# A change to a kernel

A Trainium2 kernel in raw Bass. Each change is traced through the code before it is run; then its result is given, and at the end why.

## The inputs

From the reference program:

~~~python
kernel_name = 'mk_xattn_ffn_d1_seqx_r4_236a9b'
_drawn_inputs = setup_inputs
def setup_inputs(seed: int=0):
    np.random.seed(seed)
    _w = jnp.asarray
    def _rec_inputs():
        import jax
        import jax.numpy as jnp
        _rk = jax.random.key(seed)
        x = -0.0002928 + 1 * jax.random.normal(jax.random.fold_in(_rk, 1), (2, 1024, 256), jnp.float32)
        _lenS = 1024 - jax.random.randint(jax.random.fold_in(_rk, 7), (2,), 0, max(1, 1024 // 4) + 1, jnp.int32)
        _lenS2 = 154 - jax.random.randint(jax.random.fold_in(_rk, 8), (2,), 0, max(1, 154 // 4) + 1, jnp.int32)
        _ctx_1024P = jax.random.normal(jax.random.fold_in(_rk, 11), (2, 16, 256), jnp.float32)
        _ctx_1024c = jax.random.dirichlet(jax.random.fold_in(_rk, 511), 0.3 * jnp.ones((16,), jnp.float32), (2, 154))
        _ctx_1024t = jnp.einsum('bsk,bkd->bsd', _ctx_1024c, _ctx_1024P)
        _ctx_1024t = _ctx_1024t * jax.lax.rsqrt(jnp.mean(jnp.square(_ctx_1024t)) + 1e-12) * 0.953939
        ctx_1024 = 0.000227908 + 0.99994 * (_ctx_1024t + 0.3 * jax.random.normal(jax.random.fold_in(_rk, 611), (2, 154, 256), jnp.float32))
        return (x, ctx_1024)
    x, ctx_1024 = _rec_inputs()
    def _L0_xattn_setup():
        import jax, jax.numpy as jnp
        import numpy as np
        HEADS = 16
        key = jax.random.key(seed)
        ks = jax.random.split(key, 6)
        b, n, m, dim = (2, 512, 128, 256)
        s = dim ** (-0.5)
        return {'x': jax.random.normal(ks[0], (b, n, dim), jnp.float32), 'mem': jax.random.normal(ks[1], (b, m, dim), jnp.float32), 'Wq': jax.random.normal(ks[2], (dim, dim), jnp.float32) * s, 'Wkv': jax.random.normal(ks[3], (dim, 2 * dim), jnp.float32) * s, 'Wout': jax.random.normal(ks[4], (dim, dim), jnp.float32) * s, 'bout': jnp.zeros((dim,), jnp.float32)}
    _L0_xattn_all = _L0_xattn_setup()
    _L0_xattn_in = {k: v for k, v in _L0_xattn_all.items() if k in ('Wq', 'Wkv', 'Wout', 'bout')}
    del _L0_xattn_all
    def _L0_ffn_setup():
        import jax, jax.numpy as jnp
        import numpy as np
        key = jax.random.key(seed)
        k0, k1, k2, k3 = jax.random.split(key, 4)
        B, S, D, F, E = (8, 512, 256, 512, 8)
        x = jax.random.normal(k0, (B, S, D), dtype=jnp.float32)
        Wg = jax.random.normal(k1, (D, E), dtype=jnp.float32) * 0.02
        W1 = jax.random.normal(k2, (E, D, F), dtype=jnp.float32) * 0.02
        W2 = jax.random.normal(k3, (E, F, D), dtype=jnp.float32) * 0.02
        return {'x': x, 'Wg': Wg, 'W1': W1, 'W2': W2}
    _L0_ffn_all = _L0_ffn_setup()
    _L0_ffn_in = {k: v for k, v in _L0_ffn_all.items() if k in ('Wg', 'W1', 'W2')}
    del _L0_ffn_all
    return {'x': x, 'ctx_1024': ctx_1024, 'L0_xattn_Wq': _L0_xattn_in['Wq'], 'L0_xattn_Wkv': _L0_xattn_in['Wkv'], 'L0_xattn_Wout': _L0_xattn_in['Wout'], 'L0_xattn_bout': _L0_xattn_in['bout'], 'L0_ffn_Wg': _L0_ffn_in['Wg'], 'L0_ffn_W1': _L0_ffn_in['W1'], 'L0_ffn_W2': _L0_ffn_in['W2']}
def setup_inputs(seed=0):
    import zlib
    import numpy as np
    out = dict(_drawn_inputs(seed))
    spreads = {'L0_xattn_bout': (0.0, 0.1)}
    factors = {'L0_ffn_Wg': 4.095, 'L0_ffn_W1': 3.907, 'L0_ffn_W2': 3.83}
    for name, (base, spread) in spreads.items():
        noise = np.random.default_rng([zlib.crc32(name.encode()), seed]).standard_normal(out[name].shape)
        drawn = base * np.exp(spread * noise) if base else spread * noise
        out[name] = jnp.asarray(drawn.astype(out[name].dtype))
    for name, factor in factors.items():
        out[name] = (out[name] * factor).astype(out[name].dtype)
    return out
~~~

## The kernel

This version passes the check below. Parts that the changes do not touch are left out, as marked.

~~~python
from contextlib import ExitStack
import concourse.bass as bass
from concourse import mybir
F32 = mybir.dt.float32
BF16 = mybir.dt.bfloat16
I32 = mybir.dt.int32
U32 = mybir.dt.uint32
U16 = mybir.dt.uint16
ALU = mybir.AluOpType
ACT = mybir.ActivationFunctionType
AX = mybir.AxisListType
P = 128
NB = 2
S = 1024
M = 154
D = 256
KT = D // P
H = 16
HD = D // H
NG = 4
GH = H // NG
J = M + S
JT = -(-J // P)
JP = JT * P
QT = S // P
T = NB * S
TT = T // P
E = 8
F = 512
FT = F // P
CAP = T // E
NS = (T + E * (P - 1)) // P + 1
SCALE = float(HD) ** -0.5
# ... lines 34 to 40 left out
SCALE_CUTS = 4
# ... lines 42 to 44 left out
NST = 3
# ... lines 46 to 48 left out
KROWS = NPROD * HD
SROWS = KROWS + 2
VC = 32
# ... lines 52 to 55 left out
STEP_TILES = [[0], [5, 6], [4, 7], [3, 8, 9], [1], [2]]
assert sorted(sum(STEP_TILES, [])) == list(range(JT))
STEPS = []
for _tiles in STEP_TILES:
    _col = first_query(_tiles[0]) if len(_tiles) == 1 else 0
    STEPS.append([])
    for _t in _tiles:
        STEPS[-1].append((_t, first_query(_t), _col))
        _col += S - first_query(_t)
    assert _col <= S
NSTEP = len(STEPS)
assert NSTEP * GH % NST == 0
# ... lines 68 to 75 left out
assert NPIECE % 2 == 0
def split_at_bank(c0, c1):
    out = []
    while c0 < c1:
        c = min(c1, (c0 // 512 + 1) * 512)
        out.append((c0, c))
        c0 = c
    return out
def halves(pieces):
    cut = min(range(1, len(pieces)), key=lambda i: abs(sum(p[2] - p[1] for p in pieces[:i]) - sum(p[2] - p[1] for p in pieces[i:])))
    return pieces[:cut], pieces[cut:]
# ... lines 87 to 92 stand in the diff
        def sb(name, shape, dt=F32):
            return es.enter_context(nc.sbuf_tensor(name, shape, dt))
        def sem(name):
            return es.enter_context(nc.semaphore(name))
        xe = sb("xe", [P, TT, D + E])
        xres = xe[:, :, 0:D]
        lx = xe[:, :, D:]
        wts = sb("wts", [P, E * KT * F + E * FT * D])
        w1_sb = wts[:, 0:E * KT * F]
        w2_sb = wts[:, E * KT * F:]
        VN = NB * JT * D
        v_all = wts[:, E * KT * F + E * FT * D - VN:].rearrange("p (b t n) -> p b t n", b=NB, t=JT)
# ... lines 105 to 109 left out
        c0 = GH * QT * 3
# ... lines 111 to 114 left out
        shiftT = piece_f[0:2 * GH, c0:c0 + S // 2].bitcast(BF16)
        mid = sb("mid", [P, NB * NG * S])
        xcT = mid[:, 0:NB * KT * JP].rearrange("p (b k n) -> p b k n", b=NB, k=KT)
        pk = mid[:, 0:NB * KT * S].rearrange("p (b k n) -> p b k n", b=NB, k=KT)
        raw = mid[:, NB * KT * S:NB * KT * S + S]
        den = mid[:, NB * KT * S + S:NB * KT * S + 2 * S]
        xn2a = mid[:, NB * KT * S + 2 * S:NB * KT * S + 2 * S + QT * D].rearrange("p (t n) -> p t n", t=QT)
        c0 = NB * KT * JP
# ... lines 123 to 131 left out
        lxT = mid[:, c0:c0 + S // 4]
        c0 += S // 4
# ... lines 134 to 139 left out
        q_st = [sb(f"q_st{i}", [SROWS, GH, S], BF16) for i in range(2)]
        k_st = [sb(f"k_st{i}", [SROWS, GH, JP], BF16) for i in range(2)]
        v_st = [sb(f"v_st{i}", [P, JT, GH, VC]) for i in range(2)]
        flat_t = sb("pbuf", [P, TT * XW])
        flat = flat_t[:, :]
        pbuf = flat[:, 0:2 * GH * S].rearrange("p (a h n) -> p a h n", a=2, h=GH)
# ... lines 146 to 149 left out
        c0 = WK0 + NB * 2 * D
        wq_sb = flat[:, c0:c0 + KT * D].rearrange("p (k n) -> p k n", k=KT)
        c0 += KT * D
        wkv_sb = flat[:, c0:c0 + KT * 2 * D].rearrange("p (k n) -> p k n", k=KT)
        c0 += KT * 2 * D
        rem = flat[:, c0:c0 + NREM * 512].rearrange("p (a n) -> p a n", a=NREM)
        wout_sb = sb("wout_sb", [P, KT, D + E])
        wg_sb = sb("wg_sb", [P, KT, E])
        ident = sb("ident", [P, P])
        ident_b = sb("ident_b", [P, P], BF16)
        tri = sb("tri", [P, P], BF16)
        heads = sb("heads", [P, P])
        same_e = sb("same_e", [P, P], BF16)
        prev_e = sb("prev_e", [P, P], BF16)
# ... lines 164 to 169 stand in the diff
        frow = sb("frow", [P, 4])
        stats = sb("stats", [P, TT, 6])
        mv = sb("mv", [P, TT, 2])
        ve = sb("ve", [P, TT])
        rstd = sb("rstd", [P, TT])
        nt1 = sb("nt1", [P, TT])
        shift2 = sb("shift2", [P, TT])
        sums_t = sb("sums_t", [P, GH * S // P])
        recs_t = sb("recs_t", [P, GH * S // P])
# ... lines 179 to 184 left out
        ps = es.enter_context(nc.psum_tensor("ps", [P, 4096], F32))
        def bank(i):
            return ps[:, 512 * i:512 * i + 512]
        st_ps = [ps[:, 1024 * i:1024 * i + 1024] for i in range(NST)]
        o_ps = ps[:, 1024 * NST:1024 * NST + 1024]
# ... lines 190 to 209 left out
        st_made = sem("st_made")
# ... lines 211 to 221 left out
        mid_done = sem("mid_done")
        low_done = sem("low_done")
        vcopy_done = sem("vcopy_done")
        sq_done = sem("sq_done")
        ones_made = sem("ones_made")
        norm_done = sem("norm_done")
        bound_done = sem("bound_done")
        over_done = sem("over_done")
        flag_done = sem("flag_done")
# ... lines 231 to 236 stand in the diff
        mask_done = sem("mask_done")
        pv_done = sem("pv_done")
        w1_in = sem("w1_in")
        w2_in = sem("w2_in")
        raw_done = sem("raw_done")
        packed = sem("packed")
        sums_out = sem("sums_out")
        sums_in = sem("sums_in")
        recs_done = sem("recs_done")
# ... lines 246 to 302 left out
        def jobs_of(b):
            q = [[("q", b, m, n0, 512) for n0 in range(0, S, 512)] for m in range(KT)]
            k = [[("k", b, m, a, z - a) for (a, z) in ((0, M), (M, M + 512), (M + 512, J))] for m in range(KT)]
            v = [("v", b, t) for t in range(0, JT, 2)]
            flip = [[("t", b, q4, c) for c in range(KT)] for q4 in range(2)]
            return q, k, v, flip
        q0, k0, v0, flip0 = jobs_of(0)
        q1, k1, v1, flip1 = jobs_of(1)
        JOBS = ([("c", 0), ("c", 1), k0[0][0], k0[1][0]] + flip0[0] + [k1[0][0], k1[1][0],
                q0[0][0], v0[0], k0[0][1], ("s", 0), ("w", 0)] + flip0[1]
                + [v0[1], q0[0][1], k0[0][2], q0[1][0], k0[1][1], v0[2], q0[1][1], ("g", 0), k0[1][2], v0[3]] + flip1[0]
# ... lines 314 to 319 left out
        def flipped(b, end):
            q4s = min(end - M - 1, S - 1) // 512 + 1 if end > M else 0
# ... lines 322 to 329 left out
        def n2_col(i):
            kind, b, m, n0, w = JOBS[QK[i]]
            return b * PER_B + m * PER_HALF + (n0 // 512 if kind == "q" else S // 512 + (n0 + 512 - M) // 512)
        assert sorted(n2_col(i) for i in range(len(QK))) == list(range(len(QK)))
# ... lines 334 to 336 left out
        def work(n):
            a = mid[:, work_at[0]:work_at[0] + n]
            work_at[0] += n
            assert work_at[0] <= NB * NG * S
# ... lines 341 to 352 left out
        HC = GH * HD
# ... lines 354 to 357 left out
        route = [[v_st[i][:, :, :, :].rearrange("p t h c -> p (t h c)"), 0] for i in range(2)]
        route.append([flat[:, 2 * QT * D:2 * QT * D + JT * GH * VC], 0])
        def rwork(i, n):
            buf, at = route[i]
            route[i][1] += n
            assert route[i][1] <= JT * GH * VC
# ... lines 364 to 427 left out
        c0 = 2 * 5 * HC
# ... lines 429 to 431 left out
        def _(sp):
# ... lines 433 to 439 left out
            sp.dma_start(wkv_sb[:, :, 0:D], wkv[:, :, 0:D]).then_inc(wk_in, 16)
            rows(n, 2 * n, x_in[1])
            sp.dma_start(wq_sb[:, :, :], Wq.rearrange("(k p) n -> p k n", p=P)).then_inc(wq_in, 16)
            sp.dma_start(wkv_sb[:, :, D:], wkv[:, :, D:]).then_inc(wv_in, 16)
# ... lines 444 to 450 left out
            for i in range(2):
                sp.dma_start(k_st[i][KROWS:SROWS, :, :].rearrange("p h n -> p (h n)").rearrange("p (a n) -> p a n", n=P),
                             ones_b[0:SROWS - KROWS, None, :].broadcast_to([SROWS - KROWS, GH * JP // P, P])).then_inc(ones_rows, 16)
                sp.dma_start(q_st[i][KROWS:SROWS, :, :].rearrange("p h n -> p (h n)").rearrange("p (a n) -> p a n", n=P),
                             zeros_b[0:SROWS - KROWS, None, :].broadcast_to([SROWS - KROWS, GH * S // P, P])).then_inc(ones_rows, 16)
            def store_pieces(i0, i1):
                for i in range(i0, i1):
                    kind, b, m, n0, w = JOBS[QK[i]]
                    sp.wait_ge(mid_done, i + 1)
                    sp.wait_ge(low_done, i + 1)
                    dst = (qd if kind == "q" else kd)[b, m, :, :, n0:n0 + w]
                    sp.dma_start(dst.rearrange("c p n -> p c n"), piece[:, i % NPIECES, :, 0:w]).then_inc(qk_out[i % NPIECES], 16)
            def stage(pa, b, m, products=range(NPROD)):
                for c in products:
                    for st, src, part, w in ((q_st, qd, QPART, S), (k_st, kd, KPART, J)):
                        sp.dma_start(st[pa][c:KROWS:NPROD, :, 0:w],
                                     src[bass.ds(b, 1), bass.ds(m, 1), part[c], GH * HD * pa:GH * HD * (pa + 1), :]
                                     .rearrange("b m (r d) n -> d (b m r) n", d=HD)).then_inc(qk_in[pa], 16)
# ... lines 469 to 486 left out
            def shift_rows(pa, g0):
                sp.wait_ge(flag_done, g0 // (2 * KT) + 1)
                fl = sp.value_load(flag[0:1, bass.ds(g0 // (2 * KT), 1)], min_val=0, max_val=1)
                with sp.If(fl > 0):
                    sp.wait_ge(shT_ask[pa], g0 // 2 + 1)
                    for r in range(GH):
                        sp.dma_start(q_st[pa][KROWS:SROWS, r, :], shiftT[2 * r:2 * r + 2, :]).then_inc(sh_in[pa], 16)
            def sums_away(g):
                sp.wait_ge(raw_done, g + 1)
                sp.dma_start(sums_d[g], raw[HD:P:VC, :]).then_inc(sums_out, 16)
            def pack(g):
                b, k, pa = g // NG, g % NG // 2, g % 2
                for r in range(GH):
                    at = GH * HD * pa + HD * r
                    sp.dma_start(pk[at:at + HD, b, k, :], raw[VC * r:VC * r + HD, :]).then_inc(packed, 16)
            def sums_back(g):
                sp.wait_ge(sums_out, 16 * (g + 1))
                sp.dma_start(sums_t[:, :], sums_d[g].rearrange("r (a n) -> (r a) n", n=GH * S // P)).then_inc(sums_in, 16)
            def spread(g):
                pa = g % 2
                sp.wait_ge(recs_done, g + 1)
                sp.dma_start(recs_d[g].rearrange("r (a n) -> (r a) n", n=GH * S // P), recs_t[:, :]).then_inc(recs_out, 16)
# ... lines 509 to 511 left out
                for r in range(GH):
                    at = GH * HD * pa + HD * r
                    sp.dma_start(den[at:at + HD, :], recs_d[g, r, :].partition_broadcast(HD)).then_inc(den_in, 16)
# ... lines 515 to 517 left out
            for g in range(2 * NG - 1):
# ... lines 519 to 521 left out
                if g + 2 < 2 * NG:
                    stage(g % 2, (g + 2) // NG, (g + 2) % NG // 2, range(0, NPROD // 2))
                sums_back(g)
                pack(g)
                if g + 2 < 2 * NG:
                    stage(g % 2, (g + 2) // NG, (g + 2) % NG // 2, range(NPROD // 2, NPROD))
# ... lines 528 to 534 left out
            sp.wait_ge(v_in, 2 * NG)
# ... lines 536 to 551 left out
        def _(pool):
# ... lines 553 to 560 left out
            nc.gpsimd.iota(icol, pattern=[[1, P]], base=0, channel_multiplier=0).then_inc(iota_made, 1)
            nc.gpsimd.iota(irow[:, :], pattern=[[0, 1]], base=0, channel_multiplier=1).then_inc(iota_made, 1)
            made = 0
            for i in range(2):
                nc.gpsimd.memset(v_st[i][:, :, :, :], 0.0).then_inc(st_made, 1)
                nc.gpsimd.memset(k_st[i][0:KROWS, :, J:JP].bitcast(F32), 0.0).then_inc(st_made, 1)
                made += 2
            pool.wait_ge(st_made, made)
            for i in range(2):
                nc.gpsimd.memset(v_st[i][:, 0:JT - 1, :, HD:HD + 1], 1.0).then_inc(st_made, 1)
# ... lines 571 to 578 stand in the diff
            nc.gpsimd.affine_select(out=tri[:, :], in_=tri[:, :], compare_op=ALU.is_ge, fill=NEG,
# ... lines 580 to 592 stand in the diff
                nc.gpsimd.tensor_copy(piece[:, i % NPIECES, 1, 0:w], rem[:, i % NREM, 0:w]).then_inc(mid_done, 1)
                pool.wait_ge(mid_done, i + 1)
                nc.gpsimd.tensor_tensor(piece[:, i % NPIECES, 2, 0:w], rem[:, i % NREM, 0:w],
                                        piece[:, i % NPIECES, 1, 0:w], ALU.subtract).then_inc(low_done, 1)
            pool.wait_ge(vcopy_done, len(VJ))
            def scale(g):
                b, k, at = g // NG, g % NG // 2, GH * HD * (g % 2)
                pool.wait_ge(v_in, min(g + 3, 2 * NG))
                pool.wait_ge(packed, 16 * GH * (g + 1))
                pool.wait_ge(den_in, 16 * GH * (g + 1))
                for n0 in range(0, S, S // SCALE_CUTS):
                    mine = pk[at:at + GH * HD, b, k, n0:n0 + S // SCALE_CUTS]
                    last = nc.gpsimd.tensor_tensor(mine, mine, den[at:at + GH * HD, n0:n0 + S // SCALE_CUTS], ALU.mult)
                last.then_inc(scaled, 1)
                pool.wait_ge(scaled, g + 1)
            for g in range(2 * NG - 1):
                if g + 2 < 2 * NG:
                    pool.wait_ge(pv_done, (g + 1) * NSTEP + 2)
                    load_v(g % 2, (g + 2) // NG, (g + 2) % NG // 2)
                scale(g)
            pool.wait_ge(pv_done, 2 * NG * NSTEP + 2)
# ... lines 614 to 619 left out
            nc.gpsimd.tensor_scalar(ident_2, ident_b[:, :], 2.0, None, ALU.mult).then_inc(route_made, 1)
            nc.gpsimd.tensor_scalar(fcol_n, fcol[:, :, None].broadcast_to([P, P, RUN]), -1.0, None, ALU.mult).then_inc(route_made, 1)
            nc.gpsimd.tensor_scalar(r_mark, fcol[:, 0:NS], float(P), TO_TILES, ALU.mult, ALU.add).then_inc(route_made, 1)
            nc.gpsimd.tensor_scalar(r_tilev, fcol[:, 0:TT], float(P), float(T), ALU.mult, ALU.subtract).then_inc(route_made, 1)
            pool.wait_ge(route_made, 10)
            nc.gpsimd.memset(r_keep.rearrange("p (t e) -> p t e", e=E)[:, :, 0:1], 0.0).then_inc(route_made, 1)
            nc.gpsimd.tensor_scalar(lower_e, lower_e, 1.0 / TT, None, ALU.mult).then_inc(route_made, 1)
            for half in range(2):
                pool.wait_ge(cand_made, 1 + UPPER * half)
                for n, w in enumerate(WEIGHTS[half]):
                    if n + 1 < UPPER:
                        for j in range(1, 3):
                            nc.gpsimd.tensor_scalar(r_cmp[2 * n + j - 1], r_key[half], 1.0 / w, (3 - j) / 4.0, ALU.mult,
# ... lines 633 to 635 left out
            def take(k):
                pool.sem_inc(index_there, 1)
                pool.indirect_dma_start(xs_sb[k % XRING], None, rows_d[:, :], bass.IndirectOffsetOnAxis(slot_tok[:, k:k + 1], 0),
                                        bounds_check=T - 1, oob_is_err=False).then_inc(xs_in[k % XRING], 16)
            out_rows = out.rearrange("b s d -> (b s) d")
            def give(k):
                pool.wait_ge(fy_done, k + 1 + 2)
                pool.sem_inc(index_there, 1)
                pool.indirect_dma_start(out_rows, bass.IndirectOffsetOnAxis(slot_tok[:, k:k + 1], 0), y_sb[k % RING], None,
# ... lines 645 to 660 left out
        def _(act):
# ... lines 662 to 677 left out
            for jn, job in enumerate(JOBS):
                if job[0] in "nosgm":
                    continue
                act.wait_ge(proj_ready, jn + 1)
                bk, b = job_bank(jn), job[1]
                if job[0] == "t":
                    q4, k = job[2], job[3]
                    nc.scalar.copy(xcT[:, b, k, M + 512 * q4:M + 512 * q4 + 512], bk).then_inc(tr_done, 1)
# ... lines 686 to 688 left out
                elif job[0] == "w":
                    nc.scalar.copy(woT, bk.rearrange("p (k n) -> p k n", k=KT)).then_inc(woT_done, 1)
                elif job[0] == "l":
                    nc.scalar.copy(lxT, bk[:, 0:S // 4]).then_inc(lxT_done, 1)
                elif job[0] == "c":
                    nc.scalar.copy(xcT[:, b, :, 0:M], bk[:, 0:KT * M].rearrange("p (k n) -> p k n", k=KT)).then_inc(tr_done, 1)
                elif job[0] == "v":
                    nc.scalar.copy(v_all[:, b, job[2]:job[2] + 2, :], bk.rearrange("p (t n) -> p t n", t=2)).then_inc(vcopy_done, 1)
                else:
# ... lines 698 to 700 left out
                    nc.scalar.copy(piece[:, sl, 0, 0:w], bk[:, 0:w]).then_inc(hi_done, 1)
# ... lines 702 to 704 left out
                if job[0] in "qk":
                    part_due = nqk
                    nqk += 1
                    if nqk == 7:
                        root(2)
                    if nqk == 8:
                        root(3)
                        nc.scalar.activation(warm[:, 0:1], rstd[0:1, 0:1], ACT.Exp)
            assert part_due is None
            def exps(g0):
                for s in range(NSTEP):
# ... lines 716 to 725 stand in the diff
            def take_raw(n, half):
                if n == 0:
                    act.wait_ge(pv_upper, 1)
                    act.wait_ge(sums_out, 16 * LAST)
                    act.wait_ge(packed, 16 * GH * LAST)
                else:
                    act.wait_ge(pv_done, 2 * NG * NSTEP + 2)
                nc.scalar.copy(raw[:, 512 * half:512 * half + 512], o_ps[:, 512 * half:512 * half + 512]).then_inc(last_raw, 1)
            def take_back(n, half):
                act.wait_ge(back_ready, n + 1)
                nc.scalar.copy(pk[GH * HD:P, 1, 1, 512 * half:512 * half + 512],
                               bank(BACK[half])[GH * HD:P, :]).then_inc(back_done, 1)
# ... lines 738 to 747 left out
            nc.scalar.activation(warm[:, 2:3], ones_b[0:1, 0:1], ACT.Exp)
            act.wait_ge(lsub_done, 1)
            nc.scalar.activation(r_probs, r_probs, ACT.Exp).then_inc(lexp_done, 1)
# ... lines 751 to 776 left out
            def ffn_w(k):
                e = act.value_load(r_texp[0:1, k:k + 1], min_val=0, max_val=E - 1)
                act.wait_ge(fh_ready, k + 1)
                nc.scalar.copy(w1c_sb[k % 2], w1_sb[:, bass.ds(e * (KT * F), KT * F)]).then_inc(fw_done, 1)
# ... lines 781 to 788 left out
            def tiles(k0, k1):
# ... lines 790 to 799 left out
            tiles(0, NS_MOST)
            fl = act.value_load(more[0:1, 0:1], min_val=0, max_val=1)
            with act.If(fl > 0):
                tiles(NS_MOST, NS)
        @blk.tensor
        def _(pe):
            pe.sem_inc(exp_done, NST)
# ... lines 807 to 838 left out
            for jn, job in enumerate(JOBS):
                b, bk = job[1], job_bank(jn)
# ... lines 841 to 844 left out
                if job[0] == "t":
                    q4, k = job[2], job[3]
                    for i in range(4):
                        pe.wait_ge(xn_done, b * QT + 4 * q4 + i + 1)
                        last = nc.tensor.transpose(bk[:, i * P:(i + 1) * P],
                                                   xn[:, b * QT + 4 * q4 + i, k * P:(k + 1) * P], ident[:, :])
                elif job[0] == "c":
                    pe.wait_ge(ident_made, 2)
                    pe.wait_ge(ctx_in, 32)
                    for k in range(KT):
                        nc.tensor.transpose(bk[:, k * M:k * M + P], ctx_sb[:, b, 0, k * P:(k + 1) * P], ident[:, :])
                        last = nc.tensor.transpose(bk[:, k * M + P:k * M + M],
                                                   ctx_sb[0:M - P, b, 1, k * P:(k + 1) * P], ident[0:M - P, 0:M - P])
                elif job[0] == "v":
                    t = job[2]
                    pe.wait_ge(wv_in, 16)
                    pe.wait_ge(pad_done, 1)
# ... lines 862 to 869 stand in the diff
                    for k in range(KT):
                        last = nc.tensor.matmul(bk[:, 0:E], mean_f, wg_sb[:, k, :], start=(k == 0), stop=(k == KT - 1))
                elif job[0] == "w":
                    for k in range(KT):
                        for i in range(KT):
                            last = nc.tensor.transpose(bk[:, k * D + i * P:k * D + (i + 1) * P], wout_sb[:, i, k * P:(k + 1) * P],
                                                       ident[:, :])
                elif job[0] == "l":
                    pe.wait_ge(wgc_done, 1)
                    pe.wait_ge(tr_done, flipped(b, J))
                    for k in range(KT):
                        for c in range(4):
                            a = M + S // 4 * c
                            last = nc.tensor.matmul(bk[32 * c:32 * c + 32, 0:S // 4], wgc[:, k, :], xcT[:, b, k, a:a + S // 4],
                                                    start=(k == 0), stop=(k == KT - 1), skip_group_check=True)
                elif job[0] == "g":
                    pe.wait_ge(woT_done, 1)
                    for i in range(KT):
                        for k in range(KT):
                            last = nc.tensor.matmul(bk[:, i * E:(i + 1) * E], woT[:, k, i * P:(i + 1) * P], wgc[:, k, 0:E],
                                                    start=(k == 0), stop=(k == KT - 1))
                    for k in range(KT):
                        last = nc.tensor.matmul(bk[:, KT * E:(KT + 1) * E], bout_c[:, k:k + 1].broadcast_to([P, P]), wgc[:, k, 0:E],
                                                start=(k == 0), stop=(k == KT - 1))
                elif job[0] == "m":
                    pe.wait_ge(lxT_done, b + 1)
                    for i in range(2):
                        last = nc.tensor.transpose(bk[:, i * P:(i + 1) * P], lxT[:, i * P:(i + 1) * P], ident[:, :])
                elif job[0] == "n":
                    pe.wait_ge(heads_made, 1)
                    pe.wait_ge(bound_done, 2 * KT * (b + 1))
                    last = nc.tensor.matmul(bk[:, 0:2 * KT], heads[:, :], bpeak[:, b, :, :].rearrange("p m c -> p (m c)"),
                                            start=True, stop=True)
                elif job[0] == "o":
                    pe.wait_ge(over_done, b + 1)
                    last = nc.tensor.matmul(bk[0:1, 0:1], over[:, b:b + 1], ones_b[:, 0:1], start=True, stop=True)
                else:
# ... lines 907 to 909 left out
                    pe.wait_ge(tr_done, flipped(b, c0 + w))
                    for k in range(KT):
                        w_ap = (wq_sb if job[0] == "q" else wkv_sb)[:, k, m * P:(m + 1) * P]
                        last = nc.tensor.matmul(bk[:, 0:w], w_ap, xcT[:, b, k, c0:c0 + w],
                                                start=(k == 0), stop=(k == KT - 1))
                last.then_inc(proj_ready, 1)
            for jn in range(len(JOBS) - NBK, len(JOBS) - 2):
                free_bank(jn)
            pe.wait_ge(low_done, len(QK))
            pe.wait_ge(ones_rows, 16 * 4)
# ... lines 920 to 925 stand in the diff
                                                    k_st[pa][:, r, t * P + c:t * P + c + 32],
                                                    q_st[pa][:, r, q0 + a - c0:q0 + z - c0], start=True, stop=True,
                                                    skip_group_check=True)
                last.then_inc(st_ready, 1)
            def values(pa, s, g0, half):
                pieces = VALUE_PIECES[s][half]
                if s == 0:
                    for jn in range(len(JOBS) - 2, len(JOBS)):
                        free_bank(jn)
                    if g0:
                        pe.wait_ge(raw_done, g0)
                    pe.wait_ge(v_in, g0 + 1)
                    pe.wait_ge(exp_done, (g0 * NSTEP + s) * GH + GH + NST)
                elif s == NSTEP - 1 and half == 0:
                    assert all(a >= first_query(t) + P for (t, a, z, dc) in pieces)
                    pe.wait_ge(exp_done, (g0 * NSTEP + s) * GH + GH + NST)
                else:
                    pe.wait_ge(mask_done, g0 * ((NSTEP - 1) * GH) + s * GH)
# ... lines 944 to 950 stand in the diff
                elif g0 == LAST and s == NSTEP - 1:
                    last.then_inc(pv_upper, 1)
            def maxima(pa, g0):
                pe.wait_ge(exp_done, g0 * (NSTEP * GH) + NST)
                with pe.Fori(0, GH) as r:
                    i = 0
                    for qt in range(QT):
                        for (c0, w) in max_pieces(qt):
                            pe.wait_ge(mx_done[pa], r * NPIECE + ((g0 // 2) * (GH * NPIECE) + i + 1))
                            b0 = st_ps[0][:, 512 * (i % 2):512 * (i % 2) + w]
                            last = nc.tensor.matmul(b0, q_st[pa][0:KROWS, bass.ds(r, 1), qt * P:(qt + 1) * P],
                                                    k_st[pa][0:KROWS, bass.ds(r, 1), c0:c0 + w],
                                                    start=True, stop=True, skip_group_check=True)
                            if c0 + w == M + P * (qt + 1):
                                last = nc.tensor.matmul(b0[:, w - P:w], ident_b[:, :], tri[:, :], start=False, stop=True,
                                                        skip_group_check=True)
# ... lines 967 to 969 left out
                bt = st_ps[0][0:2 * GH, 0:512].bitcast(BF16)
# ... lines 971 to 980 left out
            def group(pa, g0, fl, before_g=None):
# ... lines 982 to 984 left out
                for s in range(NSTEP):
                    for r in range(NST):
                        scores(pa, s, r, g0)
                    values_before(0, pa, s, g0, before_g)
                    scores(pa, s, NST, g0)
                    values_before(1, pa, s, g0, before_g)
            for g in range(2 * NG):
# ... lines 992 to 1001 left out
            pe.wait_ge(exp_done, 2 * NG * NSTEP * GH + NST - 2)
            pe.wait_ge(scaled, NG)
            pe.wait_ge(extra_done, 2)
            wout(0)
            for half in range(2):
                values(1, NSTEP - 1, 2 * NG - 1, half)
# ... lines 1008 to 1019 left out
            pe.wait_ge(exp_done, 2 * NG * NSTEP * GH + NST)
# ... lines 1021 to 1033 left out
            pe.wait_ge(scaled, 2 * NG - 1)
# ... lines 1035 to 1046 left out
            for i in range(ROUNDS):
                at = bank(1 + i % 2)[:, 0:3]
                nc.tensor.matmul(at, ones_b[:, :], offset_b[:, 0:3], start=True, stop=False, skip_group_check=True)
                pe.wait_ge(acnt_done, i + 1)
                nc.tensor.matmul(at[:, 2:3], same_h[:, :], cnt_a[:, 0:1], start=False, stop=True, skip_group_check=True)
                pe.wait_ge(cnt_done, i + 1)
                nc.tensor.matmul(at[:, 0:2], same_e[:, :], cnt_d[:, 0:2], start=False, stop=True,
                                 skip_group_check=True).then_inc(tot_ready, 1)
                keep_running(9)
            at = bank(5)[:, 0:1]
            nc.tensor.matmul(at, ones_b[:, :], offset_b[:, 3:4], start=True, stop=False, skip_group_check=True)
            pe.wait_ge(acnt_done, ROUNDS + 1)
            nc.tensor.matmul(at, same_h[:, :], lt_n[:, 0:1], start=False, stop=False, skip_group_check=True)
            pe.wait_ge(cnt_done, ROUNDS + 1)
            nc.tensor.matmul(at, same_h[:, :], eq_n[:, 0:1], start=False, stop=False, skip_group_check=True)
            nc.tensor.matmul(at, prev_e[:, :], eq_n[:, 0:1], start=False, stop=True, skip_group_check=True).then_inc(tot_ready, 1)
# ... lines 1063 to 1067 left out
            nc.tensor.matmul(rank, before[:, :], r_ind[:, TT:], start=True, stop=False, skip_group_check=True)
            nc.tensor.matmul(rank, unbefore, r_ind[:, 0:TE], start=False, stop=False, skip_group_check=True)
# ... lines 1070 to 1072 left out
            nc.tensor.matmul(rank, r_tot, prev_s, start=False, stop=False, skip_group_check=True)
            pe.wait_ge(size_done, 1)
            nc.tensor.matmul(rank, r_size, lower_e, start=False, stop=True, skip_group_check=True).then_inc(rank_ready, 1)
            keep_running(20)
            pe.wait_ge(tile_v_done, 1)
            nc.tensor.matmul(bank(3)[:, 0:2 * NS], ones_b[:, :], none_v, start=True, stop=False, skip_group_check=True)
            pe.wait_ge(row_v_done, 1)
            for t in range(TT):
                pe.wait_ge(tile_made, t // RUN + 1)
                last = nc.tensor.matmul(bank(3)[:, 0:2 * NS], in_tile[t // RUN][:, :, t % RUN],
                                        token_v[:, :, :, t].rearrange("p c n -> p (c n)"), start=False, stop=(t == TT - 1),
                                        skip_group_check=True)
# ... lines 1085 to 1119 left out
            def tiles(k0, k1):
# ... lines 1121 to 1130 left out
            tiles(0, NS_MOST)
            fl = pe.value_load(more[0:1, 0:1], min_val=0, max_val=1)
            with pe.If(fl > 0):
                tiles(NS_MOST, NS)
        @blk.vector
        def _(v):
            steps = [0]
            def seq(ins):
                steps[0] += 1
                ins.then_inc(dve_step, 1)
                v.wait_ge(dve_step, steps[0])
# ... lines 1142 to 1144 left out
            nc.vector.memset(xcT[:, :, :, J:JP], 0.0).then_inc(pad_done, 1)
# ... lines 1146 to 1155 left out
            def refine(c, rooted):
# ... lines 1157 to 1159 left out
                seq(nc.vector.scalar_tensor_tensor(w, a, -0.5, a, ALU.mult, ALU.mult))
                seq(nc.vector.tensor_tensor(w, w, ve[:, 4 * c:4 * c + 4], ALU.mult))
                seq(nc.vector.scalar_tensor_tensor(a, w, 1.5, a, ALU.add, ALU.mult))
            def scale_rows(tiles, src, dst, done):
                for t in tiles:
                    nc.vector.tensor_scalar(dst(t), src(t), mv[:, t, 0:1], rstd[:, t:t + 1],
                                            ALU.subtract, ALU.mult).then_inc(done, 1)
# ... lines 1167 to 1194 left out
            def cut_piece(i):
                kind, b, m, n0, w = JOBS[QK[i]]
                v.wait_ge(hi_done, i + 1)
                if i >= NREM:
                    v.wait_ge(low_done, i - NREM + 1)
# ... lines 1200 to 1204 left out
            assert all(JOBS[QK[i]][4] == M for i in range(EARLY))
# ... lines 1206 to 1223 left out
                v.wait_ge(ident_made, 2)
                nc.vector.tensor_copy(ident_b[:, :], ident[:, :]).then_inc(pad_done, 1)
                indices(ALU.logical_shift_right, 4)
                nc.vector.tensor_scalar(heads[:, :], fcol[:, :], frow[:, 0:1], None, ALU.is_equal).then_inc(heads_made, 1)
                v.wait_ge(heads_made, 1)
            def expert_constants():
                seq(nc.vector.tensor_copy(same_e[:, :], heads[:, :]))
            def order_constants():
                indices(None, 0)
# ... lines 1233 to 1238 stand in the diff
                seq(nc.vector.memset(offset_b[:, 0:2], 0.0))
                seq(nc.vector.memset(offset_b[:, 2:4], float(T // (2 * P))))
            def count_constants():
                seq(nc.vector.tensor_scalar(same_h[:, :], same_e[:, :], -0.5, None, ALU.mult))
                seq(nc.vector.tensor_scalar(unbefore, before[:, :], -1.0, None, ALU.mult))
                for whole, cut in ((same_e[:, :], same_s[:, :]), (prev_e[:, :], prev_s)):
                    seq(nc.vector.tensor_copy(cut[:, 0:TT], whole[:, 0:TT]))
                    seq(nc.vector.tensor_tensor(cut[:, TT:], whole[:, TT:], whole[:, 0:TE - TT], ALU.subtract))
            def bound(b):
# ... lines 1248 to 1252 left out
            def count_over(b):
# ... lines 1254 to 1258 left out
                seq(nc.vector.tensor_tensor(bnd[:, 2 * KT:3 * KT], peaks[:, :, 0], peaks[:, :, 1], ALU.mult))
# ... lines 1260 to 1271 left out
            def fold_gates():
# ... lines 1273 to 1276 left out
                seq(nc.vector.tensor_tensor(std1, ve[:, :], rstd[:, :], ALU.mult))
            def first_logits(b):
# ... lines 1279 to 1281 left out
                mine = lx[:, b * QT:(b + 1) * QT, :]
                seq(nc.vector.tensor_tensor(mine.rearrange("p (c i) e -> p c i e", i=2),
                                            job_bank(jn)[:, 0:2 * P].rearrange("p (i c e) -> p c i e", i=2, c=4)[:, :, :, 0:E],
                                            std1[:, b * QT:(b + 1) * QT].rearrange("p (c i) -> p c i", i=2)[:, :, :, None]
                                            .broadcast_to([P, 4, 2, E]), ALU.mult))
                nc.vector.tensor_tensor(mine, mine, bw[:, None, :].broadcast_to([P, QT, E]), ALU.add).then_inc(lx_done, 1)
# ... lines 1288 to 1338 left out
            def take_maxima(pa, g0):
                i = 0
                for r in range(GH):
                    for qt in range(QT):
                        for j, (c0, w) in enumerate(max_pieces(qt)):
                            v.wait_ge(mx_ready[pa], (g0 // 2) * (GH * NPIECE) + i + 1)
                            nc.vector.reduce_max(mx[:, r, qt, j:j + 1], st_ps[0][:, 512 * (i % 2):512 * (i % 2) + w],
# ... lines 1346 to 1356 left out
                nc.vector.tensor_copy(shiftT[:, :], st_ps[0][0:2 * GH, 0:512].bitcast(BF16)).then_inc(shT_ask[pa], 1)
# ... lines 1358 to 1360 left out
                    v.wait_ge(recs_out, 16 * g)
                nc.vector.reciprocal(recs_t[:, :], sums_t[:, :]).then_inc(recs_done, 1)
            def masks(g0):
                for s in range(1, NSTEP):
                    if g0 == 0 and s == NSTEP - 2:
                        digit_constants()
                    if g0 == 1 and s == NSTEP - 1:
                        count_constants()
                    if g0 > 0 and s == NSTEP - (3 if g0 == LAST else 2):
                        reciprocals(g0 - 1)
# ... lines 1371 to 1376 stand in the diff
                                w, off = 2 * P - M, M - P
                            a = pbuf[:, s % 2, r, c0:c0 + w]
                            last = nc.vector.scalar_tensor_tensor(a, a, 3.0e38, seen[:, off:off + w], ALU.min, ALU.mult)
                        last.then_inc(mask_done, 1)
            def take_outputs(g0):
                v.wait_ge(biased, TT // 2)
                v.wait_ge(pv_done, g0 * NSTEP + NSTEP + 2)
                if g0:
                    v.wait_ge(sums_out, 16 * g0)
                    v.wait_ge(packed, 16 * GH * g0)
# ... lines 1387 to 1393 left out
            seq(nc.vector.memset(mx, -3.0e38))
            v.wait_ge(flag_done, 2)
            for g in range(2 * NG):
# ... lines 1397 to 1424 left out
            def divide(n, half):
                v.wait_ge(flip_ready, n + 1)
                src = bank(4 + half).rearrange("p (g c) -> p g c", c=VC)
                seq(nc.vector.reciprocal(rec[:, half, :], src[:, :, HD]))
                nc.vector.tensor_tensor(on_sb[:, half, HC:].rearrange("p (g d) -> p g d", d=HD), src[:, :, 0:HD],
                                        rec[:, half, :, None].broadcast_to([P, 4 * GH, HD]), ALU.mult).then_inc(on_done, 1)
# ... lines 1431 to 1467 left out
            seq(nc.vector.scalar_tensor_tensor(nt1[:, :], rstd[:, :], -0.5, rstd[:, :], ALU.mult, ALU.mult))
            seq(nc.vector.tensor_tensor(nt1[:, :], nt1[:, :], ve[:, :], ALU.mult))
            seq(nc.vector.scalar_tensor_tensor(rstd[:, :], nt1[:, :], 1.5, rstd[:, :], ALU.add, ALU.mult))
            nc.vector.tensor_tensor(pr, pr, rstd[:, :, None].broadcast_to([P, TT, E]), ALU.mult).then_inc(lsub_done, 1)
            nc.vector.scalar_tensor_tensor(shift2[:, :], mv[:, :, 0], -1.0, rstd[:, :], ALU.mult, ALU.mult).then_inc(refined, 1)
# ... lines 1473 to 1475 left out
            nc.vector.scalar_tensor_tensor(pr, pr, 0.5, r_max[:, :, None].broadcast_to([P, TT, E]),
                                           ALU.mult, ALU.mult).then_inc(probs_done, 1)
# ... lines 1478 to 1483 left out
            for half, weights in enumerate(WEIGHTS):
# ... lines 1485 to 1487 left out
                for n, w in enumerate(weights):
# ... lines 1489 to 1497 left out
                    if i == 0:
                        seq(nc.vector.tensor_scalar(r_int, bits, (1 << LOW) - 1, None, ALU.bitwise_and))
                        seq(nc.vector.tensor_scalar(r_low, r_int, 0.5 / (1 << LOW), 0.25 + 0.25 / (1 << LOW), ALU.mult, ALU.add))
                    if n:
                        count(nc.vector.tensor_scalar(nxt[:, :], cand[:, :], 4.0, -2.25, ALU.mult, ALU.add))
# ... lines 1503 to 1518 left out
            seq(nc.vector.tensor_tensor_scan(r_scan, r_one, r_eq, 0.0, ALU.mult, ALU.add))
            v.wait_ge(acnt_done, ROUNDS + 1)
            seq(nc.vector.scalar_tensor_tensor(r_order, r_side, APART, r_scan, ALU.mult, ALU.add))
# ... lines 1522 to 1529 left out
            seq(nc.vector.tensor_tensor_scan(r_peak, r_keep, r_held, 0.0, ALU.mult, ALU.max))
# ... lines 1531 to 1544 left out
            seq(nc.vector.tensor_tensor(r_tmp, bank(1)[:, 0:TE], r_hot, ALU.mult))
# ... lines 1546 to 1551 left out
            nc.vector.tensor_tensor(token_v[:, 0, :, :], of_tile, r_tilev[:, None, :].broadcast_to([P, NS, TT]), ALU.mult).then_inc(tile_v_done, 1)
# ... lines 1553 to 1555 left out
            seq(nc.vector.tensor_scalar(r_nt, r_nt, TO_TILES, 1.0 / P, ALU.subtract, ALU.mult))
            count(nc.vector.tensor_tensor_scan(r_end, r_one[:, 0:E], r_nt, 0.0, ALU.mult, ALU.add))
# ... lines 1558 to 1573 left out
            nc.vector.tensor_tensor(gate_v, of_tile.rearrange("p n t -> p t n")[:, :, None, :].broadcast_to([P, TT, 3, NS]),
                                    r_gs.rearrange("p c t -> p t c")[:, :, :, None].broadcast_to([P, TT, 3, NS]), ALU.mult).then_inc(gate_v_done, 1)
            v.wait_ge(gates_ready, 1)
            seq(nc.vector.tensor_scalar(slot_gate[:, :], bank(5)[:, 0:NS], 2.0, None, ALU.mult))
            for part in range(1, 3):
                seq(nc.vector.scalar_tensor_tensor(slot_gate[:, :], bank(5)[:, part * NS:(part + 1) * NS], 2.0, slot_gate[:, :],
                                                   ALU.mult, ALU.add))
            def ffn_y(k):
# ... lines 1582 to 1585 left out
                nc.vector.scalar_tensor_tensor(y_sb[k % RING], bank(6 + k % 2)[:, 0:D], slot_gate[:, k:k + 1],
                                               xs_sb[k % XRING][:, D:XW], ALU.mult, ALU.add).then_inc(fy_done, 1)
            def ffn_v(k):
                e = v.value_load(r_texp[0:1, k:k + 1], min_val=0, max_val=E - 1)
                v.wait_ge(fy_ready, k + 1)
                nc.vector.tensor_copy(w2c_sb[k % 2], w2_sb[:, bass.ds(e * (FT * D), FT * D)]).then_inc(fv_done, 1)
            def tiles(k0, k1):
# ... lines 1593 to 1601 left out
            tiles(0, NS_MOST)
            v.wait_ge(texp_done, 2)
            fl = v.value_load(more[0:1, 0:1], min_val=0, max_val=1)
            with v.If(fl > 0):
                tiles(NS_MOST, NS)
_INS = ["x", "ctx_1024", "L0_xattn_Wq", "L0_xattn_Wkv", "L0_xattn_Wout", "L0_xattn_bout",
        "L0_ffn_Wg", "L0_ffn_W1", "L0_ffn_W2"]
_OUTS = [((NB, S, D), "float32")]
_SCRATCH = [("token_rows", (T, XW), F32),
            ("q_cut", (NB, KT, 3, P, S), BF16),
            ("k_cut", (NB, KT, 3, P, J), BF16),
            ("sums", (NB * NG, GH, S), F32),
            ("reciprocals", (NB * NG, GH, S), F32)]
# ... lines 1615 to 1631 left out
~~~

## The check

Each version is built for the chip and then run in the instruction-level simulator with its race detector on. The run must end, and the outputs must be finite and agree with the reference within bounds. A version can fail by a data race, a semaphore race, a deadlock, NaN or inf, wrong values, a read of memory that it has not written, or a refusal by the build. The simulator fills memory that was never written with NaN and refuses most reads of bytes that still belong to an earlier tile.

## Change 1, to the kernel above

~~~diff
--- before.py
+++ after.py
@@ -87,6 +87,9 @@
 VALUE_PIECES = [halves(sorted(((t, a, z, c0 - q0) for (t, q0, c0) in step for (a, z) in split_at_bank(q0, S)),
                               key=lambda p: -p[1])) for step in STEPS]
 LAST = NB * NG - 1
+SHORT = JT - 1
+SHORT_KEYS = J - SHORT * P
+assert SHORT_KEYS <= 32 and GH == 4 and any(len(tiles) > 1 and tiles[-1] == SHORT for tiles in STEP_TILES)
 def xattn_ffn(nc, x, ctx, Wq, Wkv, Wout, bout, Wg, W1, W2, out, rows_d, qd, kd, sums_d, recs_d, force_shift=False):
     es = ExitStack()
     with es:
@@ -164,6 +167,7 @@
         before = sb("before", [P, P], BF16)
         ones_b = sb("ones_b", [P, P], BF16)
         seen = sb("seen", [P, P])
+        seen_short = sb("seen_short", [P, 32])
         irow = sb("irow", [P, 1], I32)
         ir2 = sb("ir2", [P, 1], I32)
         fcol = sb("fcol", [P, P])
@@ -231,6 +235,7 @@
         ones_rows = sem("ones_rows")
         rows_sent = sem("rows_sent")
         v_in = sem("v_in")
+        short_in = sem("short_in")
         biased = sem("biased")
         st_ready = sem("st_ready")
         exp_done = sem("exp_done")
@@ -571,8 +576,9 @@
                 made += 1
             pool.wait_ge(st_made, made)
             for i in range(2):
-                nc.gpsimd.memset(v_st[i][0:J - (JT - 1) * P, JT - 1, :, HD:HD + 1], 1.0).then_inc(st_made, 1)
-                made += 1
+                for r in range(GH):
+                    nc.gpsimd.memset(v_st[i][32 * r:32 * r + SHORT_KEYS, SHORT, r, HD:HD + 1], 1.0).then_inc(st_made, 1)
+                    made += 1
             pool.wait_ge(st_made, made)
             nc.gpsimd.memset(tri[:, :], 0.0).then_inc(tri_made, 1)
             pool.wait_ge(tri_made, 1)
@@ -580,13 +586,19 @@
                                     base=0, pattern=[[-1, P]], channel_multiplier=1).then_inc(tri_made, 1)
             def load_v(pa, b, m):
                 g = 2 * m + pa
-                nc.gpsimd.tensor_copy(v_st[pa][:, :, :, 0:HD],
-                                      v_all[:, bass.ds(b, 1), :, bass.ds(g * (GH * HD), GH * HD)]
-                                      .rearrange("p b t (h c) -> p (b t) h c", h=GH)).then_inc(v_in, 1)
+                for r in range(GH):
+                    nc.gpsimd.tensor_copy(v_st[pa][32 * r:32 * r + 32, SHORT, r, 0:HD],
+                                          v_all[32 * r:32 * r + 32, b, SHORT, (g * GH + r) * HD:(g * GH + r + 1) * HD]).then_inc(short_in, 1)
+                    pool.wait_ge(short_in, (b * NG + g) * GH + r + 1)
+                nc.gpsimd.tensor_copy(v_st[pa][:, 0:SHORT, :, 0:HD],
+                                      v_all[:, b, 0:SHORT, g * (GH * HD):(g + 1) * (GH * HD)]
+                                      .rearrange("p t (h c) -> p t h c", h=GH)).then_inc(v_in, 1)
+                pool.wait_ge(v_in, b * NG + g + 1)
             for i in range(len(QK)):
                 w = JOBS[QK[i]][4]
                 if i == PER_B + 5:
                     pool.wait_ge(vcopy_done, len(VJ) // 2)
+                    pool.wait_ge(low_done, i)
                     for pa in range(2):
                         load_v(pa, 0, 0)
                 pool.wait_ge(lo_done, i + 1)
@@ -716,10 +728,11 @@
                     c0 = STEPS[s][0][2]
                     c1 = STEPS[s][-1][2] + S - STEPS[s][-1][1]
                     for r in range(GH):
+                        end = c1 - SHORT_KEYS if STEPS[s][-1][0] == SHORT and r < GH - 1 else c1
                         act.wait_ge(st_ready, (g0 * NSTEP + s) * GH + r + 1)
                         if r == 0:
                             act.wait_ge(pv_done, g0 * NSTEP + s + 1)
-                        nc.scalar.activation(pbuf[:, s % 2, r, c0:c1], st_ps[(s * GH + r) % NST][:, c0:c1], ACT.Exp,
+                        nc.scalar.activation(pbuf[:, s % 2, r, c0:end], st_ps[(s * GH + r) % NST][:, c0:end], ACT.Exp,
                                              scale=SCALE).then_inc(exp_done, 1)
             for g in range(2 * NG):
                 exps(g)
@@ -862,8 +875,15 @@
                     pe.wait_ge(tr_done, flipped(b, (t + 2) * P))
                     for i in range(2):
                         for k in range(KT):
-                            last = nc.tensor.matmul(bk[:, i * D:(i + 1) * D], xcT[:, b, k, (t + i) * P:(t + i + 1) * P],
-                                                    wkv_sb[:, k, D:2 * D], start=(k == 0), stop=(k == KT - 1))
+                            if t + i < SHORT:
+                                last = nc.tensor.matmul(bk[:, i * D:(i + 1) * D], xcT[:, b, k, (t + i) * P:(t + i + 1) * P],
+                                                        wkv_sb[:, k, D:2 * D], start=(k == 0), stop=(k == KT - 1))
+                                continue
+                            for r in range(GH):
+                                mine = bk[32 * r:32 * r + 32, i * D:(i + 1) * D].rearrange("p (g h c) -> p g h c", g=NG, h=GH)
+                                w_ap = wkv_sb[:, k, D:2 * D].rearrange("p (g h c) -> p g h c", g=NG, h=GH)
+                                last = nc.tensor.matmul(mine[:, :, r, :], xcT[:, b, k, SHORT * P:SHORT * P + 32], w_ap[:, :, r, :],
+                                                        start=(k == 0), stop=(k == KT - 1), skip_group_check=True)
                 elif job[0] == "s":
                     pe.wait_ge(w2_small, 48)
                     pe.wait_ge(mean_made, 2)
@@ -920,6 +940,12 @@
             def scores(pa, s, r, g0):
                 pe.wait_ge(exp_done, (g0 * NSTEP + s) * GH + r + 1)
                 for (t, q0, c0) in STEPS[s]:
+                    if t == SHORT:
+                        for h in range(GH if r == GH - 1 else 0):
+                            last = nc.tensor.matmul(st_ps[(s * GH + r) % NST][32 * h:32 * h + 32, c0:c0 + SHORT_KEYS],
+                                                    k_st[pa][:, h, t * P:t * P + 32], q_st[pa][:, h, q0:S],
+                                                    start=True, stop=True, skip_group_check=True)
+                        continue
                     for (a, z) in split_at_bank(c0, c0 + S - q0):
                         for c in range(0, P, 32):
                             last = nc.tensor.matmul(st_ps[(s * GH + r) % NST][c:c + 32, a:z],
@@ -944,7 +970,7 @@
                 for (t, a, z, dc) in pieces:
                     for r in range(GH):
                         last = nc.tensor.matmul(o_ps[32 * r:32 * r + 32, a:z], v_st[pa][:, t, r, :],
-                                                pbuf[:, s % 2, r, a + dc:z + dc],
+                                                pbuf[:, s % 2, GH - 1 if t == SHORT else r, a + dc:z + dc],
                                                 start=(t == 0), stop=(t == STEP_TILES[-1][-1]), skip_group_check=True)
                 if half == 1:
                     last.then_inc(pv_done, 1)
@@ -1233,6 +1259,8 @@
                 seq(nc.vector.tensor_scalar(before[:, :], fcol[:, :], frow[:, 0:1], None, ALU.is_gt))
                 seq(nc.vector.tensor_tensor(prev_e[:, :], before[:, :], same_e[:, :], ALU.mult))
                 seq(nc.vector.tensor_scalar(seen[:, :], fcol[:, :], frow[:, 0:1], None, ALU.is_ge))
+                for r in range(GH):
+                    seq(nc.vector.tensor_copy(seen_short[32 * r:32 * r + 32, :], seen[0:32, 0:32]))
             def digit_constants():
                 for half in range(2):
                     seq(nc.vector.memset(start_c[:, half:half + 1], 3.0 * WEIGHTS[half][0]))
@@ -1371,6 +1399,11 @@
                     for r in range(GH):
                         v.wait_ge(exp_done, (g0 * NSTEP + s) * GH + r + 1 + NST)
                         for (t, q0, c0) in STEPS[s]:
+                            if t == SHORT:
+                                if r == GH - 1:
+                                    a = pbuf[:, s % 2, r, c0:c0 + SHORT_KEYS]
+                                    last = nc.vector.scalar_tensor_tensor(a, a, 3.0e38, seen_short[:, 0:SHORT_KEYS], ALU.min, ALU.mult)
+                                continue
                             w = min(P, S - q0)
                             off = 0
                             if t == 1:
~~~

### Trace

1. Hunks in order.
 - Constants: J = 1178, JT = 10, so SHORT = 9 and SHORT_KEYS = 26, plus an assert on STEP_TILES.
 - `seen_short` [128, 32] F32 in SBUF, and semaphore `short_in`.
 - Pool: ones of tile 9 in `v_st` go to rows 32r..32r+25 of head r. `load_v` is split into four diagonal copies and one main copy, with own waits, and a `low_done` wait is added.
 - Act: exps of the step holding tile 9 stop 26 columns early for r < 3.
 - PE: V projection of tile 9 goes by column tile. Scores of tile 9 are issued only at r = 3, for all heads. Values read pbuf slot 3 for tile 9.
 - DVE: builds `seen_short`; mask of tile 9 only at r = 3.

2. Assert and layout. 26 <= 32 and GH = 16/4 = 4; step 3 is [3, 8, 9], ending in 9. The body of `first_query` is left out. The mask code treats tile 1 specially with offset M - P = 26 and gives the others offset 0, so tile t starts at query tP - M: 230, 870, 998. Widths are 794, 154, 26, so tile 9 sits at c0 = 948 and ends at c1 = 974. S - q0 = 26 = SHORT_KEYS. Columns 948..974 lie within the second bank of a 1024-column slot, so omitting `split_at_bank` crosses no bank.

3. Are the ones and zero rows of `v_st` right? The whole tensor is zeroed first and `pool.wait_ge(st_made, made)` follows. The new loop adds 8 increments and counts `made` by 8 (6 becomes 14), then waits. Partition starts are 0, 32, 64, 96 with 26 rows, inside one quadrant each. Any wait on st_made by another engine would be in omitted lines; none is printed. Head r at tile 9 now has nonzero values only in rows 32r..32r+31.

4. `load_v` counts. Calls run (0,0,0), (1,0,0), then for g = 0: pa 0, b 0, m 1, so its local g is 2. In general b*NG + g runs 0, 1, 2, ... 7. First call: short waits are 1, 2, 3, 4, main wait 1. Third call: 9..12, main 3. Last (g = 5 of the loop): b = 1, m = 1, pa = 1, index 7, short waits 29..32, main 8. Each equals the increments issued so far, all by Pool, so none blocks for ever. PE's `v_in` wait of g0 + 1 is covered: the main copy is issued only after the short copies completed. `scale(g)` waits min(g+3, 8), which is already reached.

5. Does the added `pool.wait_ge(low_done, i)` hang? At i = PER_B + 5, Pool has issued i increments of low_done, one per earlier trip, and nothing printed holds them back; it passes. The overwrite of `v_st[pa]` for g + 2 still follows `pool.wait_ge(pv_done, (g + 1) * NSTEP + 2)`, all of group g with the initial two.

6. V projection, job t = 8. i = 0 is tile 8, the old path over bank columns 0..255. i = 1 is tile 9: for k, for r, output rows 32r..32r+31, columns 256..511 viewed as (g h c), head r: [32, 4, 16]. The stationary operand is [128, 32] and the moving one [128, 4, 16], both at partition 0; the output starts at quadrant starts. Question: does start at k = 0 for r = 1 destroy r = 0's bits before k = 1? The Trainium skill's PSUM page states that the zero region is the bank times the quadrants written, so quadrant 0 keeps its bits. Tile 8's bits are cleared but its data is complete and stays. The existing "l" job uses the same k-outer, column-tile-inner form.

7. The ACT copy then reads the whole bank, `v_all[:, b, job[2]:job[2] + 2, :]`, including columns of other heads in each quadrant that this job no longer writes. Are they never-written NaN? job_bank is left out, so assume rotation over at most eight banks. Under eight banks, jobs 8 (q, 512 columns), 9 (v), 10 (k, 512), 19 (k, 512), 4 (t), 13 (t), 14 (t), 15 (v) fill banks 0..7 entirely, before the first tile-9 job, which comes after the 27 jobs printed. The stale values are finite. Their destination is off the diagonal of `v_all`; `load_v` reads for tile 9 only rows 32r..32r+31 at columns (g*4+r)*16, exactly the projected ones. So the leftovers reach nothing.

8. Rows 26..31 of each block come from xcT columns 1178..1183, zeroed under `pad_done`, which PE waits on. Their V is zero.

9. Scores at step 3. r = 0, 1, 2 issue tiles 3 and 8, so `last` is tile 8's matmul and st_ready still rises once. r = 3 has slot (12+3) % 3 = 0 and, after tiles 3 and 8, four matmuls: rows 32h, columns 948..973, keys 1152..1183 of head h, queries 998..1023. All 128 partitions of those columns are written. The key padding is zeroed in the product rows and set to ones in the extra rows, so the scores are finite. The wait exp_done (g0*6+3)*4+4 with the initial NST frees the slot. The K extent is SROWS as before, and the shift rows of head h come with q_st head h.

10. Act. For r = 0..2, `end` = 974 - 26 = 948: columns 948..973 of those slots, not written this time, are not read. For r = 3 the range reaches 974. The other steps do not end in SHORT and keep c1.

11. Masks. r < 3 skip tile 9, with `last` from tile 8. r = 3 waits exp_done ...+4+NST, then multiplies [128, 26] by seen_short. mask_done still rises once per r. Row 32h + i keeps column j when j >= i; rows i = 26..31 get 0 for j <= 25. The first operand is bounded by 3.0e38, so no inf times zero appears. Both SBUF inputs start in partition 0, so the quadrant hang of the Trainium skill's VectorE page cannot arise here.

12. `seen_short` writer: four copies from seen[0:32, 0:32] to partitions 0, 32, 64, 96. Is a shift between quadrants legal? The skill's VectorE page tracks the input and output start quadrants separately and makes a change of either only a held instruction. There is one input, 32 partitions, aligned starts. `seq` waits for seen first and for each copy. order_constants also makes `seen`, so it precedes the masks; its call site is left out.

13. Values at step 3. dc = 948 - 998 = -50, piece 998..1024 reads pbuf columns 948..974 of slot 3 for each r. Lhs v_st[:, 9, r] is zero outside quadrant r, so head r picks its own block, and its ones column sums 26 keys. The wait is mask_done g0*20 + 12, all four masks of step 3, so head 0 reading slot 3 is ordered. Reuse of slot 3 waits at r == 0 for pv_done, which covers the whole earlier step. start and stop tiles (0 and 2) are unchanged.

14. Space and late reuse: +128 B per partition and one semaphore; a total cannot be formed from printed lines. The w2 load over `v_all` is held by `sp.wait_ge(v_in, 2 * NG)`, which now implies the short copies too.

15. Weighing. No fault was found. The riskiest access is the whole-bank copy over columns not projected; it is closed by the earlier full-bank jobs and by `load_v` reading only diagonal blocks. Second comes head r reading pbuf slot 3, closed by the mask_done wait. What remains open is omitted code, chiefly job_bank and the SBUF total. The forecast is a pass.

Verdict before the run: it passes the check (chance of passing: 85 in 100).

### Result

The version passed the check. It also gave the right result on a Trainium2 chip.

## Why change 1 passed

A near version failed with a data race:

~~~text
RaceCondition: Serialization hazard (Pool instruction with Q7 core 2 reading SBUF partitions 32-47 then Pool instruction with Q7 core 0 reading SBUF partitions 32-47): the earlier instruction is Pool instruction #59 and engine Pool is only synchronized with Pool instructions through #58 when the current instruction issues; two Q7 cores both reading, or both writing, the same 16 SBUF partitions at the same time can corrupt data and hang the Pool engine (seen on trn2 hardware). Make the Pool engine wait for the earlier instruction's completion before it issues the current one.
Earlier instruction:
[cut]
~~~

From that version to this one:

~~~diff
--- before.py
+++ after.py
@@ -236,4 +236,5 @@
         rows_sent = sem("rows_sent")
         v_in = sem("v_in")
+        short_in = sem("short_in")
         biased = sem("biased")
         st_ready = sem("st_ready")
@@ -588,12 +589,15 @@
                 for r in range(GH):
                     nc.gpsimd.tensor_copy(v_st[pa][32 * r:32 * r + 32, SHORT, r, 0:HD],
-                                          v_all[32 * r:32 * r + 32, b, SHORT, (g * GH + r) * HD:(g * GH + r + 1) * HD])
+                                          v_all[32 * r:32 * r + 32, b, SHORT, (g * GH + r) * HD:(g * GH + r + 1) * HD]).then_inc(short_in, 1)
+                    pool.wait_ge(short_in, (b * NG + g) * GH + r + 1)
                 nc.gpsimd.tensor_copy(v_st[pa][:, 0:SHORT, :, 0:HD],
                                       v_all[:, b, 0:SHORT, g * (GH * HD):(g + 1) * (GH * HD)]
                                       .rearrange("p t (h c) -> p t h c", h=GH)).then_inc(v_in, 1)
+                pool.wait_ge(v_in, b * NG + g + 1)
             for i in range(len(QK)):
                 w = JOBS[QK[i]][4]
                 if i == PER_B + 5:
                     pool.wait_ge(vcopy_done, len(VJ) // 2)
+                    pool.wait_ge(low_done, i)
                     for pa in range(2):
                         load_v(pa, 0, 0)
~~~

The weak place is the mix of start partitions that `load_v` now brings to Pool. The message states that two Q7 cores must not both read, or both write, the same 16 partitions at once; Pool's cores are counted from an operand's start partition. A full-width instruction puts core 2 on partitions 32-47, while the copy from `v_all[32 * r:32 * r + 32, ...]` at r = 1 puts core 0 there.

The near version had no waits for Pool's own completions directly around these copies. Its message has a core 2 instruction first, #59, then core 0, with Pool synchronized only through #58. The pair is not named. The first is likely the previous trip's `tensor_tensor(piece[:, i % NPIECES, 2, 0:w], ...)`, whose `low_done` Pool had not waited for, and the second the r = 1 copy.

The change adds three kinds of wait: `pool.wait_ge(low_done, i)` before the first `load_v`, the `short_in` wait after each quadrant copy, and `pool.wait_ge(v_in, b * NG + g + 1)` after the full-width copy, so the next call's quadrant copies do not start beside that copy. In the loop, `pool.wait_ge(scaled, g + 1)` finishes `scale` before the next `load_v`. The `load_v` before the change copied all partitions from start 0. `scale` already started at partition 64 for odd g, but its `v_in` wait before and its `scaled` wait after kept it apart from those copies. Which wait alone would suffice is not run.

The trace in hindsight. Step 4 decides most: its counts recount correctly (third call 9..12 and 3, last call 29..32 and 8), and it notes that the main copy is issued only after the short copies completed. But steps 4 and 5 test the waits for hanging, and step 4 also for what PE's `v_in` wait covers. None asks what they prevent, two Q7 cores on one 16-partition block, so the main risk closed unseen and step 15 ranked others above it. Step 7 assumed the bank rotation, step 2 derived `first_query` from the mask offsets, and steps 12 and 14 rested on left-out lines; the pass settles those doubts for the simulator, and the right result on the chip bears them out.

To carry over. When Pool compute instructions with start partitions 32, 64 or 96 are put beside full-width ones, map each operand's partitions to Q7 cores counted from its start, and require a completion wait or an explicit drain wherever two instructions both read, or both write, a 16-partition block with different cores.
